# A change to a kernel

A Trainium2 kernel in Tile for eight cores. Each change is traced through the code before it is run; then its result is given, and at the end why.

## The inputs

From the reference program:

~~~python
kernel_name = 'mk_prb_d1_jaxref_r4_431418'
~~~

The reference program's inputs, by name, type and shape, before any split over the cores:

~~~text
L0_attn_hidden_states: bfloat16 [8, 512, 512]
L0_attn_w_q: bfloat16 [512, 512]
L0_attn_w_kv: bfloat16 [64, 512]
L0_attn_w_proj: bfloat16 [512, 512]
L0_attn_b_proj: bfloat16 [512]
L0_ffn_gate_w: bfloat16 [32, 512]
L0_ffn_gate_bias: bfloat16 [32]
L0_ffn_fc1_w: bfloat16 [256, 512]
L0_ffn_fc2_w: bfloat16 [512, 256]
L0_ffn_w1: bfloat16 [32, 256, 256]
L0_ffn_w2: bfloat16 [32, 256, 256]
L0_ffn_shared_up_w: bfloat16 [1024, 512]
L0_ffn_shared_down_w: bfloat16 [512, 1024]
~~~

## The kernel

This version passes the check below. Parts that the changes do not touch are left out, as marked.

~~~python
import numpy as np
import ml_dtypes
import concourse.tile as tile
import concourse.bass as bass
from concourse import mybir
from concourse.dve_ops import TENSOR_MUL_SAT, TENSOR_TENSOR_REDUCE_ADD_MIN
from concourse.libnrt import (PhysicalAddress, get_dma_mask_from_physical,
                              logical_to_physical_core_id)
F32 = mybir.dt.float32
BF = mybir.dt.bfloat16
FP16 = mybir.dt.float16
U16 = mybir.dt.uint16
U32 = mybir.dt.uint32
I32 = mybir.dt.int32
AF = mybir.ActivationFunctionType
ALU = mybir.AluOpType
AX = mybir.AxisListType
NBF = ml_dtypes.bfloat16
def input_shard_spec():
    return {"L0_attn_hidden_states": (("core_a", "core_b", "hbm"), None, None)}
def _tables():
    d = 32
# ... lines 23 to 31 left out
    cq, sq = np.cos(fr) * sc, np.sin(fr) * sc * sgn
# ... lines 33 to 36 left out
def kernel(tc, ins, outs):
    nc = tc.nc
    x = ins["L0_attn_hidden_states"][0]
    W = {k[3:]: v for k, v in ins.items()}
    of = outs[0].rearrange("b s f -> (b s) f")
    E = mybir.EngineType
# ... lines 43 to 59 left out
    with tc.sbuf_pool(name="s", bufs=1) as sp, tc.psum_pool(name="pa", bufs=1) as pa:
        def T(shape, dt, name, bufs=1, tag=None):
            return sp.tile(shape, dt, name=name, bufs=bufs, tag=tag or name)
        def PS(name, shape=(128, 512), dt=F32, tag="mm", bufs=None, pool=pa):
            bufs = bufs or {"mm": 2}.get(tag, 1)
            return pool.tile(list(shape), dt, name=name, tag=tag, bufs=bufs)
        man = tc.manual_schedule(engines={E.PE, E.Activation, E.DVE, E.SP, E.Pool})
        man.__enter__()
        def tload(dst, src):
            return nc.sync.dma_start_transpose(out=dst, in_=src)
        def loadT(name, src, cols, **kw):
            t = T([128, cols // 128, src.shape[0]], BF, name, **kw)
            tload(t[:], src)
            return t
# ... lines 74 to 104 left out
        w1T = [[T([128, 2, 1024], BF, f"w1T{g}{i}") for i in range(2)] for g in range(4)]
# ... lines 106 to 122 left out
        wl = wload()
        def wnext(n):
            for _ in range(n):
                next(wl, None)
# ... lines 127 to 159 left out
        GA = lambda name, shape, dt=F32: PS(name, shape, dt, tag="ga", bufs=2, pool=pb1)
# ... lines 161 to 173 left out
        def normv(b):
            if b < 2:
                nc.scalar.activation(xn[:, b, :], xs[:, b, :], AF.Identity, bias=nb[:, b:b + 1], scale=rs[:, b:b + 1])
            else:
                nc.vector.tensor_scalar(xn[:, b, :], xs[:, b, :], mv[:, b, 0:1], rs[:, b:b + 1],
                                        op0=ALU.subtract, op1=ALU.mult)
        def norm(b):
            if b < 2:
                normv(b)
            pt = PS(f"xt{b}", (128, 4, 128), BF, tag="q", bufs=2, pool=pb1)
            for c in range(4):
                nc.tensor.transpose(pt[:, c, :], xn[:, b, c * 128:(c + 1) * 128], idn)
            return pt
        xt = {}
# ... lines 188 to 205 left out
        upp = {}
        def up(i, tag, ev=True):
            p = upp[i] = PS(f"up{i}", tag=tag, pool=pa if tag != "pp" else psp)
            for c in range(4):
                nc.tensor.matmul(p[:], lhsT=upT[:, c, i * 128:(i + 1) * 128], rhs=xnT[:, c, :],
                                 start=(c == 0), stop=(c == 3))
            if ev:
                up_out(i)
        def up_out(i):
            p = upp[i]
            if i > 5:
                nc.vector.tensor_scalar(hs[:, i, :], p[:], 0.0, None, op0=ALU.max)
            else:
                nc.scalar.activation(hs[:, i, :], p[:], AF.Relu)
        def sq(i, dve):
            if dve:
                nc.vector.tensor_tensor(hs[:, i, :], hs[:, i, :], hs[:, i, :], ALU.mult)
            else:
                nc.scalar.activation(hs[:, i, :], hs[:, i, :], AF.Square)
        pk = PS("pk", (128, 4, 64), tag="mm")
        for b in range(4):
            for c in range(4):
                nc.tensor.matmul(pk[:, b, :], lhsT=xnT[:, c, b * 128:(b + 1) * 128], rhs=wkvT[:, c, :],
                                 start=(b == 0 and c == 0), stop=(b == 3 and c == 3), skip_group_check=True)
        kf = T([128, 4, 32], F32, "kf")
        nc.scalar.copy(kf[:], pk[:, :, 0:32])
        nc.scalar.copy(vaug[:, :, 0:32], pk[:, :, 32:64])
        pq, qf = {}, {}
        def qproj(b):
            pq[b] = PS(f"pq{b}", tag="q", pool=pb1, bufs=2)
            for c in range(4):
                nc.tensor.matmul(pq[b][:], lhsT=xnT[:, c, b * 128:(b + 1) * 128], rhs=wqT[:, c, :],
                                 start=(c == 0), stop=(c == 3))
            tag = "pb" if b in (0, 3) else "pT"
            qf[b] = T([128, 16, 32], BF if b < 3 else F32, f"qf{b}", 3, tag)
            nc.scalar.copy(qf[b][:].rearrange("p h d -> p (h d)"), pq[b][:])
        qproj(0)
# ... lines 243 to 256 left out
        pr = GA("pr", (128, 5, 4))
        nc.tensor.matmul(pr[:, 0:4, :], lhsT=tri, rhs=sel[:], start=True, stop=False, skip_group_check=True)
        for b in range(3):
            nc.tensor.matmul(pr[:, b + 1:4, :], lhsT=ones[:],
                             rhs=sel[:, b:b + 1, :].broadcast_to([128, 3 - b, 4]),
                             start=False, stop=False, skip_group_check=True)
        for b in range(4):
            nc.tensor.matmul(pr[:, 4, :], lhsT=ones[:], rhs=sel[:, b, :], start=False, stop=(b == 3),
                             skip_group_check=True)
        qproj(3)
        xlp = T([128, 512, 2], BF, "xlp")
        def xlat(l):
            p = PS(f"xl{l}", tag=f"y{l}")
            for c in range(4):
                nc.tensor.matmul(p[:], lhsT=fc1T[:, c, l * 128:(l + 1) * 128], rhs=xnT[:, c, :],
                                 start=(c == 0), stop=(c == 3))
            nc.scalar.copy(xlp[:, :, l], p[:])
# ... lines 274 to 285 left out
        def rotary_ops(b, eng):
            dt, tb = (BF, tabh) if b < 3 else (F32, tab)
            q1 = T([128, 16, 32], dt, f"q1{b}", 3, "t")
            q2 = T([128, 16, 32], dt, f"q2{b}", 3, "h")
            pv = qf[b]
            bc = lambda k, lo, hi: tb[:, b, k, lo:hi].unsqueeze(1).broadcast_to([128, 16, hi - lo])
            yield eng.tensor_tensor(q1[:], pv[:], bc(0, 0, 32), ALU.mult)
            yield eng.tensor_tensor(q2[:, :, 0:16], pv[:, :, 16:32], bc(1, 0, 16), ALU.mult)
            yield eng.tensor_tensor(q2[:, :, 16:32], pv[:, :, 0:16], bc(1, 16, 32), ALU.mult)
            yield eng.tensor_tensor(qk[b][:, 0:512].rearrange("p (h d) -> p h d", d=32), q1[:], q2[:], ALU.add)
        def rotary(b, eng):
            for _ in rotary_ops(b, eng):
                pass
        def flip(b):
            tload(qkT[:, b], qk[b][:])
        rotary(3, nc.gpsimd)
        regs, shp, py, hh = {}, {}, {}, {}
        def load_counts(*engines):
            for en in engines:
                _, regs[en] = nc.values_load_multi_w_load_instructions(
                    cnti[0:1, 0:4], engines=[en], min_val=1, max_val=512,
                    skip_runtime_bounds_check_because="counts of 512 tokens, at least 1")
        def shapes():
            for g in range(4):
                n_pe, n_act, n_dve = regs[E.PE][g], regs[E.Activation][g], regs[E.DVE][g]
                sp1, sp2 = nc.tensor.shape_register(2 * g), nc.tensor.shape_register(2 * g + 1)
                nc.tensor.move_shape([sp1, sp2], [[(1, n_pe)], [(2, n_pe)]])
                sa1, sa2, sa3 = (nc.scalar.shape_register(3 * g + i) for i in range(3))
                nc.scalar.move_shape([sa1, sa2, sa3], [[(1, n_act), (512, 2)], [(1, n_act)], [(2, n_act)]])
                sv = (nc.vector.shape_register(2 * g), nc.vector.shape_register(2 * g + 1))
                nc.vector.move_shape(list(sv), [[(1, n_dve)], [(2, n_dve)]])
                shp[g] = (sp1, sp2, sa1, sa2, sa3, sv)
        msb = T([128, 4, 32], F32, "msb")
        gneg = T([128, 4, 4], F32, "gneg")
# ... lines 320 to 325 left out
        ws = T([128, 4], F32, "ws")
        b16 = T([128, 16, 32], FP16, "b16", 6, "swb")
        a16 = T([128, 16, 16], FP16, "a16")
        a16r = T([128, 16, 8, 16], FP16, "a16r", 3, "pT")
# ... lines 330 to 347 left out
        nc.vector.scalar_tensor_tensor(cw[:], cw[:], 2.5, bce(ws[:]), op0=ALU.mult, op1=ALU.mult)
        nc.scalar.activation(cw[:], cw[:], AF.Ln, bias=epst[:, 1:2])
        for l in range(2):
            nc.scalar.activation(sw[:, l].rearrange("p b (g z) -> p b g z", g=4)[:, :, :, 0:4],
# ... lines 352 to 365 left out
        nc.vector.tensor_tensor(xpos[:].rearrange("p g b j -> p b g j"),
                                cht[:, 176:184].unsqueeze(1).unsqueeze(1).broadcast_to([128, 4, 4, 8]),
                                v[:].unsqueeze(3).broadcast_to([128, 4, 4, 8]), ALU.mult)
        pw = [PS(f"pw{l}", (128, 4, 128), BF, tag="mm") for l in range(2)]
        for l in range(2):
            for b in range(4):
                nc.tensor.transpose(pw[l][:, b, :], sw[:, l, b, :], idn)
            (nc.vector.tensor_copy, nc.scalar.copy)[l](swT[:, :, l], pw[l][:].rearrange("p b t -> p (b t)"))
        pi = GA("pi", (128, 128))
        for b in range(4):
            for g in range(4):
                nc.tensor.matmul(pi[:, g * 32:(g + 1) * 32],
                                 lhsT=a16r[:, b * 4 + g].rearrange("p a b -> p (a b)"),
                                 rhs=b16[:, b * 4 + g, :], start=(b == 0 and g == 0), stop=(b == 3 and g == 3),
                                 skip_group_check=True)
        qproj(1)
        qproj(2)
# ... lines 383 to 386 left out
        for _ in r0:
            pass
        flip(0)
        wnext(1)
        load_counts(E.PE, E.Activation)
        pc = GA("pc", (128, 128))
        nc.tensor.matmul(pc[:], lhsT=cht[:, 48:176], rhs=xpos[:].rearrange("p g b j -> p (g b j)"),
                         start=True, stop=True)
        up(0, "y0")
        up(1, "y1")
        nc.vector.tensor_scalar(cidx[:, :, 0:32], pc[:].rearrange("p (g c) -> p g c", g=4), 512.0, None, op0=ALU.add)
        rotary(1, nc.vector)
        flip(1)
        rotary(2, nc.vector)
        xg = T([128, 4, 516, 2], BF, "xg")
        swg = T([128, 516, 2], BF, "swg")
        nc.gpsimd.indirect_copy(out=swg[:].rearrange("p s l -> p (s l)").bitcast(F32),
                                data=swT[:].rearrange("p s l -> p (s l)").bitcast(F32),
                                idxs=idw[:, 0:33], i_know_this_is_slow=True)
        rw = [swg] + [T([128, 512, 2], BF, f"rw{a}") for a in range(1, 4)]
        for a in range(1, 4):
            nc.sync.dma_start(out=rw[a][0:128:32], in_=swg[a:128:32, 0:512, :])
        flip(2)
        flip(3)
        wnext(1)
        for g in range(4):
            nc.gpsimd.indirect_copy(out=xg[:, g].rearrange("p s l -> p (s l)").bitcast(F32),
                                    data=xlp[:].rearrange("p s l -> p (s l)").bitcast(F32),
                                    idxs=idx[:, g * 32:g * 32 + 33], i_know_this_is_slow=True)
        swb = []
        for g in range(4):
            for a in range(4):
                t = T([128, 512, 2], BF, f"swb{g}{a}", 6, "swb")
                nc.gpsimd.partition_broadcast(t[:].rearrange("p s l -> p (s l)"),
                                              rw[a][32 * g:32 * g + 1, 0:512, :].rearrange("p s l -> p (s l)"))
                swb.append(t)
        nc.gpsimd.tensor_tensor(warm[:], warm[:], warm[:], ALU.add)
        pb1_cm.__exit__(None, None, None)
        projT = T([128, 4, 512], BF, "projT", 1, "xnT")
        ps_cm = tc.psum_pool(name="pb2", bufs=1, reuse_waits="tile")
        psp = ps_cm.__enter__()
        on = T([128, 4, 512], BF, "on", 1, "xnon")
        oT = T([128, 4, 4, 128], BF, "oT", 1, "wqT")
        def bank(name, tag, shape=(128, 512), dt=F32):
            if tag == "s":
                return PS(name, shape, dt, "s", 3, psp)
            return PS(name, shape, dt, tag, pool=psp if tag == "pp" else pa)
        def scores(*units, tags=None):
            jobs = []
            for i, m in enumerate(units):
                B, j = bs[m // 4], m % 4
                nm = f"s{B.b}_{B.n}_{j}"
                B.ps[j] = bank(nm, tags[i] if tags else "y1" if B.late and j == 0 else "s")
                jobs.append([(B, j, u) for u in range(B.U)])
            for i in range(4):
                for job in jobs:
                    for B, j, u in job[i:i + 1]:
                        nk = B.nk
                        nc.tensor.matmul(B.ps[j][:, u * nk:(u + 1) * nk],
                                         lhsT=qkT[32 * j:32 * j + 32, B.b, B.n * B.U + u, :],
                                         rhs=qkT[32 * j:32 * j + 32, 0:B.b + 1, 4, :], start=True, stop=True)
        late = [0]
        class Batch:
            def __init__(self, b, n):
                self.b, self.n, self.nk = b, n, 128 * (b + 1)
                self.U = {0: 4, 1: 2, 2: 1, 3: 1}[b]
                self.late = b == 2
                self.ps, self.pbs, self.pTs, self.pfs = {}, {}, {}, {}
            def softmax(self, j):
                U, nk, b2 = self.U, self.nk, self.b == 2
                if not self.late and j == 0:
                    self.pb = T([128, U, 4, nk], BF, f"pb{self.b}{self.n}", 3, "pb")
                ms = []
                for u in range(U):
                    s1 = self.ps[j][:, u * nk:(u + 1) * nk]
                    nmx = T([128, 1], F32, f"nmx{self.b}{self.n}{u}{j}", 8, "nmx")
                    nc.vector.custom_op(TENSOR_TENSOR_REDUCE_ADD_MIN, out=s1, in0=s1,
                                        in1=cbt[:, 768 - nk:768], s0=3e38, s1=-1.0,
                                        accum_out=nmx[:])
                    ms.append((s1, nmx))
                    if u < U - 1 or b2:
                        yield
                if self.late:
                    pb = self.pbs[j] = T([128, 1, nk], BF, f"pb{self.b}{self.n}{j}", 3, "th"[late[0] % 2])
                    late[0] += 1
                else:
                    pb = self.pb[:, :, j, :]
                for u, (s1, nmx) in enumerate(ms):
                    nc.scalar.activation(pb[:, u, :], s1, AF.Exp, bias=nmx[:], scale=-1.0)
            def flip_pe(self, j, tag):
                p = self.pfs[j] = bank(f"fl{self.b}{self.n}{j}", tag, (128, 3, 128), BF)
                for kb in range(3):
                    nc.tensor.transpose(p[:, kb, :], self.pbs[j][:, 0, kb * 128:(kb + 1) * 128], idn)
            def flip_out(self, j, eng):
                if not self.pTs:
                    self.pT = T([128, 4, 3, 128], BF, f"pT{self.b}{self.n}", 1, ("w1T30", "w2T10", "w2T20", "w2T30")[self.n])
                t = self.pTs[j] = self.pT[:, j]
                eng(t, self.pfs[j][:])
            def flip(self):
                b, n, U = self.b, self.n, self.U
                self.pT = T([128, U * 4, b + 1, 128], BF, f"pT{b}{n}", 3, "pT")
                nc.sync.dma_start_transpose(out=self.pT[:].rearrange("p h k q -> p (h k) q"),
                                            in_=self.pb[:].rearrange("p u j k -> p (u j k)"))
            def av(self, w=0, heads=None, tag="pp"):
                b, n, U = self.b, self.n, self.U
                u0, u1 = 2 * w, min(2 * w + 2, U)
                nh = 4 * (u1 - u0)
                heads = range(nh) if heads is None else heads
                if heads[0] == 0:
                    self.po = bank(f"po{b}{n}{w}", tag, (128, nh, 33))
                po = self.po
                for h in heads:
                    for kb in range(b + 1):
                        nc.tensor.matmul(po[:, h, :], lhsT=self.pTs[h][:, kb, :] if self.late
                                         else self.pT[:, u0 * 4 + h, kb, :], rhs=vaug[:, kb, :],
                                         start=(h == 0 and kb == 0), stop=(h == nh - 1 and kb == b),
                                         skip_group_check=True)
            def av_out(self, w=0):
                b, n, U, po = self.b, self.n, self.U, self.po
                u0, u1 = 2 * w, min(2 * w + 2, U)
                nh = 4 * (u1 - u0)
                rc = T([128, 8], F32, f"rc{b}{n}{w}", 2, "rc")
                nc.vector.reciprocal(rc[:, 0:nh], po[:, :, 32])
                h0 = (n * U + u0) * 4
                nc.vector.tensor_tensor(
                    on[:, b, h0 * 32:(h0 + nh) * 32].rearrange("p (h d) -> p h d", d=32), po[:, :, 0:32],
                    rc[:, 0:nh].unsqueeze(2).broadcast_to([128, nh, 32]), ALU.mult)
            def out_t(self, cs, tag="pp"):
                b = self.b
                pt = self.pt = bank(f"ot{b}{self.n}", tag, (128, 4, 128), BF)
                for c in cs:
                    nc.tensor.transpose(pt[:, c, :], on[:, b, c * 128:(c + 1) * 128], idn)
            def out_c(self, cs):
                nc.scalar.copy(oT[:, self.b, cs[0]:cs[-1] + 1], self.pt[:, cs[0]:cs[-1] + 1, :])
        def ffn1(x_):
            g, e = divmod(x_, 8)
            sp1, sp2, sa1, sa2, sa3, sv = shp[g]
            o = (e % 4) * 256
            t = T([128, 2, 512], BF, f"t{x_}", 3, "t")
            h = hh[x_] = T([128, 2, 512], BF, f"h{x_}", 3, "h")
            for i in range(2):
                if i:
                    yield
                p = PS(f"u{x_}{i}")
                for l in range(2):
                    nc.tensor.matmul(p[:].shape_from_register(sp1),
                                     lhsT=w1T[g][e // 4][:, l, o + i * 128:o + i * 128 + 128],
                                     rhs=xg[:, g, 0:512, l].shape_from_register(sp2),
                                     start=(l == 0), stop=(l == 1))
                nc.vector.custom_op(TENSOR_MUL_SAT, out=t[:, i, :].shape_from_register(sv[0]),
                                    in0=p[:].shape_from_register(sv[0]),
                                    in1=swb[4 * g + e // 2][:, 0:512, e % 2].shape_from_register(sv[1]),
                                    s0=3e38, s1=0.0)
            nc.scalar.activation(h[:].shape_from_register(sa1), t[:].shape_from_register(sa1), AF.Square)
        def ffn2(x_):
            g, e = divmod(x_, 8)
            sp1, sp2, sa1, sa2, sa3, sv = shp[g]
            o = (e % 4) * 256
            if e == 0:
                py[g] = [PS(f"py{g}{l}", tag=f"y{l}") for l in range(2)]
            for l in range(2):
                for i in range(2):
                    nc.tensor.matmul(py[g][l][:].shape_from_register(sp1),
                                     lhsT=w2T[g][e // 4][:, i, o + l * 128:o + l * 128 + 128],
                                     rhs=hh[x_][:, i, :].shape_from_register(sp1),
                                     start=(e == 0 and i == 0), stop=(e == 7 and i == 1))
        def yout(g):
            sp1, sp2, sa1, sa2, sa3, sv = shp[g]
            nc.scalar.activation(yg[g][:, 0:512, 0].shape_from_register(sa3),
                                 py[g][0][:].shape_from_register(sa2), AF.Copy)
            if g < 3:
                nc.scalar.activation(yg[g][:, 0:512, 1].shape_from_register(sa3),
                                     py[g][1][:].shape_from_register(sa2), AF.Copy)
            else:
                nc.vector.tensor_copy(yg[g][:, 0:512, 1].shape_from_register(sv[1]),
                                      py[g][1][:].shape_from_register(sv[0]))
        acc = [T([128, 2, 512], F32, f"acc{i}", 1, f"w1T0{i}") for i in range(2)]
        dn = {}
        def down(b, part, parts=2):
            if part == 0:
                dn[b] = bank(f"dn{b}", "pp")
            p, w = dn[b], 8 // parts
            for c in range(w * part, w * part + w):
                nc.tensor.matmul(p[:], lhsT=hs[:, c, b * 128:(b + 1) * 128], rhs=downT[:, c, :],
                                 start=(c == 0), stop=(c == 7))
        def down_out(b):
            nc.vector.tensor_tensor(acc[b // 2][:, b % 2, :], dn[b][:], xs[:, b, :], ALU.add)
        def bias(b):
            nc.gpsimd.tensor_tensor(acc[b // 2][:, b % 2, :], acc[b // 2][:, b % 2, :], bpr[:], ALU.add)
        yab = T([128, 2, 516, 2], BF, "yab", 1, "b4")
        ylT = T([128, 512, 2], BF, "ylT", 1, "xlp")
        def gather(g):
            nc.gpsimd.indirect_copy(out=yab[:, g % 2].rearrange("p s l -> p (s l)").bitcast(F32),
                                    data=yg[g][:].rearrange("p s l -> p (s l)").bitcast(F32),
                                    idxs=cidx[:, g, 0:33], i_know_this_is_slow=True)
        def join(g):
            a = yab[:, 0, 0:512, :] if g == 1 else ylT[:]
            (nc.vector if g > 1 else nc.gpsimd).tensor_tensor(ylT[:], a, yab[:, g % 2, 0:512, :], ALU.add)
        outp = {}
        def proj(b, cs, tag=None, stop=False):
            first = tag is not None
            if first:
                outp[b] = bank(f"out{b}", tag)
            for c in cs:
                nc.tensor.matmul(outp[b][:], lhsT=oT[:, b, c, :], rhs=projT[:, c, :], start=(first and c == cs[0]),
                                 stop=(stop and c == cs[-1]))
        tok = T([128, 1], F32, "tok")
        gath = [[T([128, 8, 256] if b == 2 else [128, 4, 512], BF, f"gath{b}{i}", 1, t) for i, t in enumerate(ts)] for b, ts in enumerate((
            ("w1T10", "w1T11"), ("w2T00", "w2T01"), ("w1T20", "w1T21"), ("w2T11", "w2T21")))]
        order = (0, 1, 3, 2)
        def fc2(b, tag=None, stop=False):
            first = tag is not None
            if first:
                outp[b] = bank(f"out{b}", tag)
            for c in range(2):
                nc.tensor.matmul(outp[b][:], lhsT=ylT[:, b * 128:(b + 1) * 128, c], rhs=fc2T[:, c, :],
                                 start=(first and c == 0), stop=(stop and c == 1))
        def finish(b):
            nc.vector.tensor_tensor(xs[:, b, :], outp[b][:], acc[b // 2][:, b % 2, :],
                                    ALU.add)
            nc.sync.dma_start(out=of[b * 128:(b + 1) * 128, :], in_=xs[:, b, :])
        bs = [Batch(0, 0)] + [Batch(1, n) for n in range(2)] + [Batch(2, n) for n in range(4)] + \
             [Batch(3, n) for n in range(4)]
        ALL = (0, 1, 2, 3)
        def flip_pe(m, tag):
            bs[m // 4].flip_pe(m % 4, tag)
        def flip_out(m, eng):
            bs[m // 4].flip_out(m % 4, eng)
        def ttr(m):
            sms[m] = bs[m // 4].softmax(m % 4)
            next(sms[m])
        def ex(m):
            next(sms[m], None)
        sms = {}
        def step(m, k, mid=None):
            B, j = (-1, -1) if m is None else divmod(m, 4)
            sm = iter(()) if m is None else bs[B].softmax(j)
            f1 = iter(()) if k is None else ffn1(k)
            next(sm, None)
            if mid is not None:
                mid()
            next(f1, None)
            for _ in sm:
                pass
            for _ in f1:
                pass
            if j == 3 and not bs[B].late:
                bs[B].flip()
        scores(0, 1)
        up(2, "mm", False)
        step(0, None)
        up_out(2)
        up(3, "mm")
        up(4, "y0")
        scores(2, 3)
        step(1, None)
        load_counts(E.DVE)
        shapes()
        up(5, "y1")
        up(6, "pp", False)
        up(7, "y0", False)
        step(2, None)
        step(3, None)
        up_out(6)
        up_out(7)
        scores(28, 4)
        wnext(2)
        pe_, out_ = {}, {}
        for i, k in enumerate((14, 15, 19, 20, 23, 24, 28, 29)):
            pe_[k] = (lambda i=i: down((0, 1, 3, 2)[i // 2], i % 2))
            if i % 2:
                out_[k + 1] = (lambda i=i: down_out((0, 1, 3, 2)[i // 2]))
        def plan_av(k, B, w=0):
            pe_[k] = lambda: bs[B].av(w)
            out_[k + 1] = lambda: bs[B].av_out(w)
        plan_av(4, 0, 0)
        plan_av(6, 0, 1)
        pe_[8] = lambda: bs[0].out_t(ALL)
        out_[9] = lambda: bs[0].out_c(ALL)
        plan_av(10, 7)
        plan_av(17, 1)
        plan_av(21, 8)
        plan_av(26, 9)
        for k in range(32):
            c = k // 4
            m = (28 + 2 * c, 4 + c, 29 + 2 * c, None)[k % 4]
            early = k % 8 == 1 and k > 1
            if early:
                ffn2(k - 2)
                yout(k // 8 - 1)
            step(m, k, out_.get(k))
            if k == 0:
                scores(29)
            if m is None:
                if k < 31:
                    scores(30 + 2 * c, 5 + c, 31 + 2 * c)
                else:
                    scores(12, 13, 14, tags="sss")
                if k in (7, 11):
                    for i in range(k - 7, k - 3):
                        sq(i, i % 2 == 1)
            if k in pe_:
                pe_[k]()
            if k > 1 and not early:
                ffn2(k - 2)
            if k % 2 == 1:
                wnext(1)
            if k == 20:
                gather(0)
                gather(1)
                join(1)
                bias(0)
            if k == 28:
                gather(2)
                bias(1)
                bias(3)
            if k == 30:
                bias(2)
        wnext(30)
        ffn2(30)
        step(12, None)
        step(13, None)
        join(2)
        ffn2(31)
        yout(3)
        gather(3)
        nc.gpsimd.memset(tok[:], 0.0)
        scores(15, 16, tags=("mm", "s",))
        ttr(14)
        ttr(16)
        proj(0, (2, 3), tag="pp")
        ex(14)
        scores(17, 18, tags=("s", "y0",))
        proj(0, (0, 1))
        ex(16)
        bs[2].av(tag="y1")
        flip_pe(14, "s")
        ttr(17)
        join(3)
        ttr(18)
        flip_pe(12, "mm")
        ex(17)
        flip_pe(13, "s")
        flip_out(14, nc.scalar.copy)
        ex(18)
        ttr(15)
        flip_out(13, nc.scalar.copy)
        fc2(0, stop=True)
        bs[2].av_out()
        ex(15)
        finish(0)
        bs[10].av(tag="s")
        bs[10].av_out()
        flip_pe(16, "y0")
        flip_pe(18, "s")
        bs[2].out_t(ALL, "y1")
        scores(21, 22, tags=("s", "mm",))
        flip_out(12, nc.vector.tensor_copy)
        ttr(22)
        flip_out(16, nc.scalar.copy)
        flip_pe(17, "y0")
        bs[10].out_t(ALL, "pp")
        flip_out(18, nc.scalar.copy)
        ttr(21)
        bs[2].out_c(ALL)
        flip_pe(15, "mm")
        ex(22)
        scores(19, 20, tags=("s", "y1",))
        flip_out(17, nc.vector.tensor_copy)
        ex(21)
        fc2(1, tag="s")
        scores(27, tags=("mm",))
        flip_out(15, nc.vector.tensor_copy)
        ttr(20)
        ttr(27)
        proj(1, (2, 3))
        proj(1, (0, 1), stop=True)
        ttr(19)
        bs[10].out_c(ALL)
        scores(25, 26, tags=("y0", "s",))
        flip_pe(21, "mm")
        ex(20)
        ex(27)
        finish(1)
        flip_pe(20, "y1")
        ex(19)
        scores(23, 24, tags=("pp", "s",))
        bs[3].av(tag="s")
        ttr(25)
        flip_out(21, nc.scalar.copy)
        ex(25)
        flip_pe(22, "mm")
        fc2(3, tag="mm")
        flip_pe(19, "y0")
        ttr(23)
        ex(23)
        proj(3, (2, 3))
        ttr(26)
        ex(26)
        proj(3, (0, 1), stop=True)
        flip_out(22, nc.vector.tensor_copy)
        flip_pe(23, "s")
        ttr(24)
        flip_pe(25, "pp")
        flip_out(19, nc.vector.tensor_copy)
        flip_out(20, nc.scalar.copy)
        ex(24)
        bs[3].av_out()
        finish(3)
        flip_pe(27, "y1")
# ... lines 797 to 799 left out
        flip_pe(24, "mm")
        bs[5].av(tag="s")
        flip_out(26, nc.scalar.copy)
        flip_out(27, nc.vector.tensor_copy)
        flip_out(24, nc.vector.tensor_copy)
        bs[4].av(tag="s")
        bs[5].av_out()
        bs[6].av(0, (0, 1, 2), "s")
        bs[6].av(0, (3,))
        bs[3].out_t((0,), "mm")
        bs[5].out_t((2,), "mm")
        bs[4].av_out()
        bs[3].out_c((0,))
        fc2(2, tag="y0")
        bs[5].out_c((2,))
        bs[4].out_t((1,), "mm")
        bs[4].out_c((1,))
        proj(2, (2,))
        bs[6].av_out()
        bs[6].out_t((3,), "mm")
        proj(2, (0,))
        proj(2, (1,))
        bs[6].out_c((3,))
        proj(2, (3,), stop=True)
        for half in (slice(0, 256), slice(256, 512)):
            nc.vector.tensor_tensor(xs[:, 2, half], outp[2][:, half], acc[1][:, 0, half], ALU.add)
# ... lines 826 to 829 left out
        with tc.collective(replica_groups=[list(range(8))], shared_outs=allg + [tok[:]], sems=5) as cc:
            for arm in tc.SwitchCoreId([E.Pool], n=512):
                rank = arm.logical % 8
                root = logical_to_physical_core_id(arm.logical - rank, arm.node_id_4 & 1, trn_type="TRN2")
                if rank:
                    pad = PhysicalAddress.from_phys(root, node_id=arm.node_id_4)
                    mask = get_dma_mask_from_physical(arm.pa.phys, root)
                    send = lambda dst, src, b: cc.remote_dma(dst, src, remote_sem=cc.sems[b], pid=pad.pnc,
                                                             routing_id=pad.rid, dma_engine_mask=mask)
                    for b in order[:3]:
                        send(gath[b][rank // 4][:, rank % 4, :], xs[:, b, :], b)
                    for i in range(2):
                        send(gath[2][i][:, rank, :], xs[:, 2, 256 * i:256 * i + 256], (2, 4)[i])
                else:
                    tot = 0
                    cc.wait_entry_barrier(synchronizes=allg)
# ... lines 846 to 858 left out
~~~

## The check

Each version is built for the chip and then run in the instruction-level simulator with its race detector on. The run must end, and the outputs must be finite and agree with the reference within bounds. A version can fail by a data race, a semaphore race, a deadlock, NaN or inf, wrong values, a read of memory that it has not written, or a refusal by the build. The simulator fills memory that was never written with NaN and refuses most reads of bytes that still belong to an earlier tile. Tile gives a tile its slot at its first write; tiles of one tag take their slots in the order in which the code first writes them, while other ready work may be reordered; a deadlock over slots is found when the kernel is built. The race detector takes semaphore waits and drains, with what follows from them, as order. Queue order serves between TensorE's matmuls and transposes, except in the row-tile case below; on another engine it does not order a compute instruction's write after an earlier compute instruction's read, whatever the distance. It also counts as data races, when nothing orders them, two engines on one PSUM bank and 32-partition quadrant, reads included; two matmuls from different row tiles of one tiling mode into one bank and quadrant; and two Pool instructions in which different Q7 cores both read or both write the same 16 partitions, the cores being counted from each operand's start partition. A wait on an engine's compute instruction covers its earlier compute instructions. Most reads of SBUF or PSUM bytes last written under another tensor's name are refused, padding included.

## Change 1, to the kernel above

~~~diff
--- before.py
+++ after.py
@@ -451,11 +451,9 @@
                 self.b, self.n, self.nk = b, n, 128 * (b + 1)
                 self.U = {0: 4, 1: 2, 2: 1, 3: 1}[b]
                 self.late = b == 2
-                self.ps, self.pbs, self.pTs, self.pfs = {}, {}, {}, {}
+                self.ps, self.pbs, self.pTs, self.pfs, self.pb = {}, {}, {}, {}, None
             def softmax(self, j):
-                U, nk, b2 = self.U, self.nk, self.b == 2
-                if not self.late and j == 0:
-                    self.pb = T([128, U, 4, nk], BF, f"pb{self.b}{self.n}", 3, "pb")
+                U, nk = self.U, self.nk
                 ms = []
                 for u in range(U):
                     s1 = self.ps[j][:, u * nk:(u + 1) * nk]
@@ -464,12 +462,13 @@
                                         in1=cbt[:, 768 - nk:768], s0=3e38, s1=-1.0,
                                         accum_out=nmx[:])
                     ms.append((s1, nmx))
-                    if u < U - 1 or b2:
-                        yield
+                    yield
                 if self.late:
                     pb = self.pbs[j] = T([128, 1, nk], BF, f"pb{self.b}{self.n}{j}", 3, "th"[late[0] % 2])
                     late[0] += 1
                 else:
+                    if self.pb is None:
+                        self.pb = T([128, U, 4, nk], BF, f"pb{self.b}{self.n}", 3, "pb")
                     pb = self.pb[:, :, j, :]
                 for u, (s1, nmx) in enumerate(ms):
                     nc.scalar.activation(pb[:, u, :], s1, AF.Exp, bias=nmx[:], scale=-1.0)
@@ -518,26 +517,30 @@
                     nc.tensor.transpose(pt[:, c, :], on[:, b, c * 128:(c + 1) * 128], idn)
             def out_c(self, cs):
                 nc.scalar.copy(oT[:, self.b, cs[0]:cs[-1] + 1], self.pt[:, cs[0]:cs[-1] + 1, :])
-        def ffn1(x_):
+        pu, tt = {}, {}
+        def ffn_u(x_, i):
             g, e = divmod(x_, 8)
-            sp1, sp2, sa1, sa2, sa3, sv = shp[g]
+            sp1, sp2 = shp[g][:2]
             o = (e % 4) * 256
-            t = T([128, 2, 512], BF, f"t{x_}", 3, "t")
+            p = pu[x_, i] = PS(f"u{x_}{i}")
+            for l in range(2):
+                nc.tensor.matmul(p[:].shape_from_register(sp1),
+                                 lhsT=w1T[g][e // 4][:, l, o + i * 128:o + i * 128 + 128],
+                                 rhs=xg[:, g, 0:512, l].shape_from_register(sp2),
+                                 start=(l == 0), stop=(l == 1))
+        def ffn_t(x_, i):
+            g, e = divmod(x_, 8)
+            sv = shp[g][5]
+            if x_ not in tt:
+                tt[x_] = T([128, 2, 512], BF, f"t{x_}", 3, "t")
+            nc.vector.custom_op(TENSOR_MUL_SAT, out=tt[x_][:, i, :].shape_from_register(sv[0]),
+                                in0=pu[x_, i][:].shape_from_register(sv[0]),
+                                in1=swb[4 * g + e // 2][:, 0:512, e % 2].shape_from_register(sv[1]),
+                                s0=3e38, s1=0.0)
+        def ffn_h(x_):
+            sa1 = shp[x_ // 8][2]
             h = hh[x_] = T([128, 2, 512], BF, f"h{x_}", 3, "h")
-            for i in range(2):
-                if i:
-                    yield
-                p = PS(f"u{x_}{i}")
-                for l in range(2):
-                    nc.tensor.matmul(p[:].shape_from_register(sp1),
-                                     lhsT=w1T[g][e // 4][:, l, o + i * 128:o + i * 128 + 128],
-                                     rhs=xg[:, g, 0:512, l].shape_from_register(sp2),
-                                     start=(l == 0), stop=(l == 1))
-                nc.vector.custom_op(TENSOR_MUL_SAT, out=t[:, i, :].shape_from_register(sv[0]),
-                                    in0=p[:].shape_from_register(sv[0]),
-                                    in1=swb[4 * g + e // 2][:, 0:512, e % 2].shape_from_register(sv[1]),
-                                    s0=3e38, s1=0.0)
-            nc.scalar.activation(h[:].shape_from_register(sa1), t[:].shape_from_register(sa1), AF.Square)
+            nc.scalar.activation(h[:].shape_from_register(sa1), tt[x_][:].shape_from_register(sa1), AF.Square)
         def ffn2(x_):
             g, e = divmod(x_, 8)
             sp1, sp2, sa1, sa2, sa3, sv = shp[g]
@@ -613,101 +616,367 @@
         def flip_out(m, eng):
             bs[m // 4].flip_out(m % 4, eng)
         def ttr(m):
-            sms[m] = bs[m // 4].softmax(m % 4)
+            if m not in sms:
+                sms[m] = bs[m // 4].softmax(m % 4)
             next(sms[m])
         def ex(m):
-            next(sms[m], None)
+            for _ in sms[m]:
+                pass
         sms = {}
-        def step(m, k, mid=None):
-            B, j = (-1, -1) if m is None else divmod(m, 4)
-            sm = iter(()) if m is None else bs[B].softmax(j)
-            f1 = iter(()) if k is None else ffn1(k)
-            next(sm, None)
-            if mid is not None:
-                mid()
-            next(f1, None)
-            for _ in sm:
-                pass
-            for _ in f1:
-                pass
-            if j == 3 and not bs[B].late:
-                bs[B].flip()
+        def step(m):
+            ttr(m)
+            ex(m)
+            if m % 4 == 3:
+                bs[m // 4].flip()
         scores(0, 1)
         up(2, "mm", False)
-        step(0, None)
+        step(0)
         up_out(2)
         up(3, "mm")
         up(4, "y0")
         scores(2, 3)
-        step(1, None)
+        step(1)
         load_counts(E.DVE)
         shapes()
         up(5, "y1")
         up(6, "pp", False)
         up(7, "y0", False)
-        step(2, None)
-        step(3, None)
+        step(2)
+        step(3)
         up_out(6)
         up_out(7)
         scores(28, 4)
         wnext(2)
-        pe_, out_ = {}, {}
-        for i, k in enumerate((14, 15, 19, 20, 23, 24, 28, 29)):
-            pe_[k] = (lambda i=i: down((0, 1, 3, 2)[i // 2], i % 2))
-            if i % 2:
-                out_[k + 1] = (lambda i=i: down_out((0, 1, 3, 2)[i // 2]))
-        def plan_av(k, B, w=0):
-            pe_[k] = lambda: bs[B].av(w)
-            out_[k + 1] = lambda: bs[B].av_out(w)
-        plan_av(4, 0, 0)
-        plan_av(6, 0, 1)
-        pe_[8] = lambda: bs[0].out_t(ALL)
-        out_[9] = lambda: bs[0].out_c(ALL)
-        plan_av(10, 7)
-        plan_av(17, 1)
-        plan_av(21, 8)
-        plan_av(26, 9)
-        for k in range(32):
-            c = k // 4
-            m = (28 + 2 * c, 4 + c, 29 + 2 * c, None)[k % 4]
-            early = k % 8 == 1 and k > 1
-            if early:
-                ffn2(k - 2)
-                yout(k // 8 - 1)
-            step(m, k, out_.get(k))
-            if k == 0:
-                scores(29)
-            if m is None:
-                if k < 31:
-                    scores(30 + 2 * c, 5 + c, 31 + 2 * c)
-                else:
-                    scores(12, 13, 14, tags="sss")
-                if k in (7, 11):
-                    for i in range(k - 7, k - 3):
-                        sq(i, i % 2 == 1)
-            if k in pe_:
-                pe_[k]()
-            if k > 1 and not early:
-                ffn2(k - 2)
-            if k % 2 == 1:
-                wnext(1)
-            if k == 20:
-                gather(0)
-                gather(1)
-                join(1)
-                bias(0)
-            if k == 28:
-                gather(2)
-                bias(1)
-                bias(3)
-            if k == 30:
-                bias(2)
+        ffn_u(0, 0)
+        scores(29)
+        sq(3, True)
+        sq(5, True)
+        ffn_u(1, 0)
+        ffn_t(0, 0)
+        ffn_u(0, 1)
+        ffn_t(1, 0)
+        ffn_u(1, 1)
+        wnext(1)
+        ttr(4)
+        sq(2, False)
+        ffn_t(0, 1)
+        ffn_t(1, 1)
+        ffn_u(3, 0)
+        sq(0, False)
+        ffn_h(0)
+        ffn_u(2, 0)
+        ttr(29)
+        ffn_t(3, 0)
+        ffn2(0)
+        ffn_u(4, 1)
+        ttr(28)
+        ffn_h(1)
+        ffn_t(2, 0)
+        ex(29)
+        ttr(4)
+        ffn_u(2, 1)
+        bs[0].av(0)
+        ffn_t(4, 1)
+        ffn_u(3, 1)
+        wnext(1)
+        ex(28)
+        ffn_t(2, 1)
+        ex(4)
+        bs[0].av_out(0)
+        ffn_u(4, 0)
+        ffn_h(2)
+        wnext(1)
+        ffn_t(3, 1)
+        ffn_t(4, 0)
+        scores(30, 5, 31)
+        ffn2(1)
+        ttr(5)
+        ffn_u(5, 0)
+        ffn_u(7, 1)
+        ffn2(2)
+        ttr(5)
+        ttr(31)
+        ffn_h(3)
+        ffn_h(4)
+        ffn_t(5, 0)
+        bs[0].av(1)
+        ffn_t(7, 1)
+        ffn_u(6, 1)
+        ffn_u(5, 1)
+        wnext(1)
+        ttr(30)
+        ffn_t(6, 1)
+        ffn2(3)
+        ffn_t(5, 1)
+        bs[0].av_out(1)
+        ex(5)
+        ffn_u(6, 0)
+        ex(31)
+        ex(30)
+        ffn_h(5)
+        ffn_t(6, 0)
+        sq(4, False)
+        ffn_u(8, 0)
+        ffn_t(8, 0)
+        scores(32, 6, 33)
+        bs[0].out_t(ALL)
+        wnext(1)
+        ttr(32)
+        ffn_u(7, 0)
+        ffn_u(8, 1)
+        ttr(6)
+        ffn_t(7, 0)
+        ffn_t(8, 1)
+        ttr(33)
+        ffn2(4)
+        ffn2(5)
+        ffn_h(6)
+        ex(32)
+        ffn_u(9, 0)
+        ffn_h(7)
+        ffn_t(9, 0)
+        ffn_u(10, 0)
+        ffn2(6)
+        ffn_h(8)
+        ex(33)
+        ffn_u(10, 1)
+        ffn_t(10, 0)
+        ffn_u(9, 1)
+        ttr(6)
+        ffn_t(10, 1)
+        ffn2(7)
+        ffn_t(9, 1)
+        ex(6)
+        ffn_u(11, 0)
+        ffn_u(11, 1)
+        wnext(1)
+        ffn_t(11, 0)
+        scores(34, 7, 35)
+        sq(1, True)
+        ffn_t(11, 1)
+        bs[7].flip()
+        yout(0)
+        ffn_u(12, 1)
+        ffn2(8)
+        ffn_u(13, 0)
+        ffn_h(9)
+        ffn_t(12, 1)
+        ffn_u(13, 1)
+        ttr(7)
+        wnext(1)
+        ffn_h(10)
+        ffn2(9)
+        ffn_t(13, 0)
+        ffn_u(12, 0)
+        ffn_t(13, 1)
+        ttr(7)
+        ffn_u(14, 1)
+        ffn_h(11)
+        ffn2(10)
+        ffn_t(12, 0)
+        ffn_u(14, 0)
+        bs[0].out_c(ALL)
+        ffn_t(14, 1)
+        ttr(34)
+        ffn_u(15, 1)
+        bs[7].av(0)
+        ffn2(11)
+        ffn_t(14, 0)
+        ex(7)
+        ffn_u(15, 0)
+        ffn_h(12)
+        wnext(1)
+        ffn_h(14)
+        bs[7].av_out(0)
+        ffn_h(13)
+        ffn_t(15, 1)
+        ttr(35)
+        ex(34)
+        ffn2(12)
+        sq(7, True)
+        ex(35)
+        ffn_u(16, 1)
+        sq(6, False)
+        wnext(1)
+        down(0, 0)
+        ffn_t(16, 1)
+        scores(36, 8, 37)
+        ffn_t(15, 0)
+        down(0, 1)
+        wnext(1)
+        ttr(37)
+        ffn_u(16, 0)
+        ttr(8)
+        ffn_u(17, 1)
+        ffn2(13)
+        bs[1].flip()
+        ffn_h(15)
+        ttr(8)
+        ex(8)
+        ffn_t(16, 0)
+        ffn_u(18, 0)
+        ffn_t(17, 1)
+        ffn2(14)
+        down_out(0)
+        ex(37)
+        ttr(36)
+        ffn_u(19, 1)
+        bs[1].av(0)
+        ffn_t(18, 0)
+        ffn2(15)
+        ffn_h(16)
+        ffn_u(17, 0)
+        ffn_t(19, 1)
+        ex(36)
+        ffn_u(18, 1)
+        bs[1].av_out(0)
+        ffn_t(17, 0)
+        scores(38, 9, 39)
+        wnext(1)
+        ffn_t(18, 1)
+        ffn_h(17)
+        ffn_u(19, 0)
+        ttr(9)
+        down(1, 0)
+        ffn_u(20, 1)
+        ffn_t(19, 0)
+        ffn_u(20, 0)
+        ttr(38)
+        yout(1)
+        wnext(1)
+        bs[8].flip()
+        ttr(39)
+        ffn_t(20, 1)
+        ffn2(16)
+        ffn_h(18)
+        ex(38)
+        down(1, 1)
+        ffn_t(20, 0)
+        ffn_h(19)
+        ttr(9)
+        ffn_u(21, 0)
+        ex(39)
+        ffn_u(22, 1)
+        ffn_t(21, 0)
+        ffn2(17)
+        ffn2(18)
+        ffn_u(21, 1)
+        ex(9)
+        ffn_t(22, 1)
+        ffn_u(22, 0)
+        scores(40, 10, 41)
+        ffn2(19)
+        down_out(1)
+        ffn_h(20)
+        ffn_t(21, 1)
+        ffn_t(22, 0)
+        ttr(40)
+        ffn_u(24, 0)
+        ffn_u(23, 0)
+        ffn_h(21)
+        wnext(1)
+        bs[8].av(0)
+        bs[9].flip()
+        ffn_t(24, 0)
+        ffn2(20)
+        ffn_t(23, 0)
+        bs[8].av_out(0)
+        ffn_u(23, 1)
+        ffn2(21)
+        ffn_u(24, 1)
+        ttr(41)
+        down(3, 0)
+        ffn_t(23, 1)
+        ffn_h(22)
+        ttr(10)
+        ffn_u(25, 1)
+        ffn_h(23)
+        ffn_t(24, 1)
+        ffn_u(25, 0)
+        ttr(10)
+        wnext(1)
+        down(3, 1)
+        ffn_t(25, 1)
+        gather(0)
+        gather(1)
+        join(1)
+        bias(0)
+        ffn_u(26, 0)
+        ffn2(22)
+        ffn_t(25, 0)
+        ex(41)
+        ffn2(23)
+        ffn_h(24)
+        ffn_u(26, 1)
+        ex(10)
+        ex(40)
+        ffn_t(26, 0)
+        ffn_u(27, 0)
+        down_out(3)
+        ffn_t(26, 1)
+        yout(2)
+        scores(42, 11, 43)
+        ffn_t(27, 0)
+        gather(2)
+        bias(1)
+        bias(3)
+        bs[9].av(0)
+        ffn_h(25)
+        ffn_u(27, 1)
+        ffn_h(26)
+        ttr(11)
+        ffn2(24)
+        ttr(11)
+        ffn_t(27, 1)
+        ttr(42)
+        ffn_u(28, 1)
+        ex(11)
+        ffn2(25)
+        ffn_u(29, 1)
+        ffn_t(28, 1)
+        ffn_u(29, 0)
+        ffn2(26)
+        ttr(43)
+        ffn_t(29, 1)
+        ffn_h(27)
+        ffn_u(28, 0)
+        ffn_t(29, 0)
+        ex(42)
+        bs[9].av_out(0)
+        wnext(1)
+        ffn_t(28, 0)
+        ex(43)
+        scores(12, 13, 14, tags="sss")
+        ffn_u(30, 0)
+        ffn_h(28)
+        ffn2(27)
+        ffn_t(30, 0)
+        ffn_u(30, 1)
+        ffn_h(29)
+        ttr(12)
+        ffn_t(30, 1)
+        ffn_u(31, 0)
+        ffn2(28)
+        ffn_u(31, 1)
+        ffn2(29)
+        ffn_t(31, 0)
+        ffn_h(30)
+        ffn2(30)
+        bs[2].flip()
+        ex(12)
+        bs[10].flip()
+        ffn_t(31, 1)
+        ffn_h(31)
+        ttr(13)
+        ffn2(31)
+        join(2)
+        down(2, 0)
+        down(2, 1)
+        down_out(2)
+        bias(2)
+        wnext(1)
+        ex(13)
         wnext(30)
-        ffn2(30)
-        step(12, None)
-        step(13, None)
-        join(2)
-        ffn2(31)
         yout(3)
         gather(3)
         nc.gpsimd.memset(tok[:], 0.0)
~~~

### Trace

1. Hunks in order.
 - `Batch.__init__`/`softmax`: `self.pb` starts as None. Every unit now yields after its `custom_op`. The "pb" tile (3 slots) is made at the first Exp.
 - `ffn1` becomes `ffn_u` (PE, PSUM tag "mm", 2 slots), `ffn_t` (DVE, tag "t", 3 slots) and `ffn_h` (ACT, tag "h", 3 slots), with dicts `pu` and `tt`.
 - `ttr`/`ex`/`step`: generators are kept in `sms`, and `ex` exhausts them.
 - The 32-trip loop becomes a flat list that moves `sq`, `wnext`, `av`, `down`, `gather`, `bias`, `yout`, `flip` and `scores`.

2. Generators. The list has two each for 4, 5, 6, 7, 8, 9, 10 and 11. Units 28 to 43 (U=1) have one each. `step(0)` with U=4 calls `ttr` once, then `for _ in sms[m]` runs the other three and the Exps. Could a `next` run off the end? None is called after an `ex`. The printed tail calls are for late units, where one yield existed before as well.

3. "mm", two slots: is any third `ffn_u` written while two earlier tiles are still unread in code order?
 - Start: u00, u10, t00, u01, t10, u11, t01, t11; then u30, u20, t30, u4.1, t20, u2.1, t4.1, u3.1, t2.1, u4.0, t3.1, t4.0. Never more than two open.
 - Middle: u14.1, t12.0, u14.0, t14.1, u15.1, t14.0, u15.0, t15.1, u16.1, t16.1, t15.0. Here 15.0 outlives 16.1, but no new tile comes before both are read.
 - Through 23 to 26: u23.1, u24.1, t23.1, u25.1, t24.1, u25.0, t25.1, u26.0, t25.0, u26.1, t26.0, u27.0, t26.1, t27.0. Two at most.
 - Last: u30.0, t, u30.1, t, u31.0, u31.1, t31.0, t31.1.
 So each slot's freeing read stands earlier in the code than the next writer.

4. "t", three slots. Does each `ffn_h` follow both halves? Tested: h0 after t01, h7 after t7.0, h12 after t12.0, h15 after t15.0, h28 after t28.0, h31 after t31.1. All do, so no half is read unwritten. `ex(12)` then takes "t" after t31, in the slot of t29, freed by `ffn_h(29)`.

5. "h", three slots. h12, h14, h13 are open together; `ffn2(12)` precedes h15. h17, h18, h19 are open; `ffn2(17..19)` precede h20. h24 to h26 are open; `ffn2(24..26)` precede h27. `ex(13)` takes the slot of h29, read by `ffn2(29)`.

6. Accumulators in "y0"/"y1". `ffn2` stays in the order 0 to 31, so `start=(e == 0 ...)` and `stop=(e == 7 ...)` hold. `yout(0)` lies between `ffn2(7)` and `ffn2(8)`, `yout(1)` between 15 and 16, `yout(2)` between 23 and 24. Does `scores(28, 4)` hold "y1" at `ffn2(0)`? Unit 28 is bs[7] = Batch(3, 0), and `late = b == 2` is false, so it uses "s".

7. Score banks, "s" with three slots. (30, 5, 31) follows `ex` of 29, 28, 4; (32, 6, 33) follows 5, 31, 30; (34, 7, 35) follows 32, 33, 6; (36, 8, 37) follows 7, 34, 35; (38, 9, 39) follows 8, 37, 36; (40, 10, 41) follows 38, 39, 9; (42, 11, 43) follows 41, 10, 40; (12, 13, 14) follows 11, 42, 43. "nmx" has at most four or five open out of 8.

8. "pp", one slot: up 6, av 0, av 1, `out_t`, bs7, down 0, bs1, down 1, bs8, down 3, bs9, down 2, then proj(0). Each reader is ahead of the next writer; the widest gap is `bs[0].out_c(ALL)`, which still precedes `bs[7].av(0)`.

9. "pb" and "pT". pb order is bs0, bs7, bs1, bs8, bs2, bs9, bs10; bs2's `ex(8)` follows `bs[7].flip()`, bs9's `ex(37)` follows `bs[1].flip()`, and bs10's `ex(41)` follows `bs[8].flip()`. Every flip follows the four `ex` of its batch: bs9 after 36 to 39, bs2 after 8 to 11, bs10 after 40 to 43. pT holds at most bs2 and bs10 at the tail. All these transposes are issued from SP, a single stream; the Trainium skill's page on DMA warns only of two transposing streams in flight.

10. `hs` and `down`. Squares are 3, 5, 2, 0, 4, 1, 7, 6, each once, all before `down(0, 0)`. `down_out(0)` writes acc[0] over w1T00 long after u3; `down_out(3)` writes acc[1] over w1T01 after u7. Each `bias(b)` follows its `down_out(b)`.

11. Pool. "swb" has six slots, and broadcasts precede their readers in code, so Pool waits on DVE. The `ffn_t` order strays by at most one broadcast tile (`ffn_t(7, 1)` before `ffn_t(5, 1)`), well inside six, so no cycle forms. `gather(0)` and `gather(1)` follow `yout(1)`; `gather(2)` follows `yout(2)` and `join(1)`; `join(2)` comes after it.

12. Weights. Loop `wnext` counts, new against old: at u8 4/4, u12 6/6, u16 8/8, u20 11/10, u24 12/12, u28 14/14; `ffn2(0)` 1/1, `ffn2(4)` 5/3, `ffn2(16)` 12/9, `ffn2(28)` 15/15; `down(0, 0)` 9/7. One drops: `ffn_u(4, 1)` reads w1T01 after one, where the loop had two. Which item that is lies in `wload`, partly left out, so the printed lines do not decide. At least four loads, plus those in left-out lines, precede the loop, and `ffn2(0)` already needed w2T00 after one more, so w1T01 coming as late as that second one is unlikely.

13. PSUM sharing. Units in one bank are read by DVE and then ACT only in `ex`, after all `ttr` of that unit; Tile serialises same-bank pairs between two engines and makes the waits anew. No hand-made semaphore moved. Shape registers: `shp[g][:2]`, `[5]` and `[2]` are the former sp1/sp2, sv and sa1, on the same engines.

14. Weighing. The code order is itself a valid order for every slot checked, except the Pool waits of step 11, which resolve. The riskiest new access is `ffn_u(4, 1)` on w1T01, not closed by a printed line but probable. The riskiest slot, "t" for x=9, is closed by `ffn_h(6)`. The forecast is a pass.

Verdict before the run: it passes the check (chance of passing: 85 in 100).

### Result

The version passed the check.

## Why change 1 passed

A near version deadlocked:

~~~text
concourse.bass_interp.DeadlockException: Deadlock detected!
Tile pb201_1589 (needed by I-1590, InstActivation from kernel.py::474) is waiting for a slot of tag 't' of pool 's' (bufs=3); all of that tag's slots are held by t29_1553, t30_1583, t31_1578.
If the tiles on a line above must be live at the same time, raise bufs= for their tag or give some of them another tag.
Core 0, ins I-1596, InstActivation from kernel.py::543 deadlocked waiting for instruction I-1590, InstActivation from kernel.py::474 to start in instruction I-1596
Core 0, ins I-1598, InstActivation from kernel.py::543 deadlocked waiting for instruction I-1596, InstActivation from kernel.py::543 to start in instruction I-1598
[cut]
~~~

From that version to this one:

~~~diff
--- before.py
+++ after.py
@@ -648,334 +648,334 @@
         scores(28, 4)
         wnext(2)
+        ffn_u(0, 0)
+        scores(29)
+        sq(3, True)
+        sq(5, True)
+        ffn_u(1, 0)
+        ffn_t(0, 0)
         ffn_u(0, 1)
+        ffn_t(1, 0)
+        ffn_u(1, 1)
+        wnext(1)
+        ttr(4)
+        sq(2, False)
         ffn_t(0, 1)
-        ffn_u(1, 0)
-        ffn_t(1, 0)
-        ffn_u(0, 0)
-        sq(6, False)
-        wnext(1)
+        ffn_t(1, 1)
+        ffn_u(3, 0)
+        sq(0, False)
+        ffn_h(0)
+        ffn_u(2, 0)
+        ttr(29)
+        ffn_t(3, 0)
+        ffn2(0)
+        ffn_u(4, 1)
         ttr(28)
-        ffn_t(0, 0)
-        sq(2, False)
-        scores(29)
-        ffn_u(1, 1)
-        ffn_u(2, 0)
-        ffn_t(1, 1)
-        ffn_h(0)
-        ffn_u(3, 0)
-        ex(28)
-        ttr(29)
         ffn_h(1)
         ffn_t(2, 0)
-        ffn2(0)
-        ffn_u(4, 0)
-        wnext(1)
-        ffn_t(3, 0)
-        ffn_u(2, 1)
         ex(29)
         ttr(4)
+        ffn_u(2, 1)
         bs[0].av(0)
-        ffn_t(4, 0)
+        ffn_t(4, 1)
+        ffn_u(3, 1)
+        wnext(1)
+        ex(28)
         ffn_t(2, 1)
-        ffn_u(3, 1)
-        ttr(4)
-        ffn_u(4, 1)
-        ffn_t(3, 1)
-        wnext(1)
-        ffn_t(4, 1)
-        ffn_h(2)
-        wnext(1)
         ex(4)
         bs[0].av_out(0)
+        ffn_u(4, 0)
+        ffn_h(2)
+        wnext(1)
+        ffn_t(3, 1)
+        ffn_t(4, 0)
+        scores(30, 5, 31)
+        ffn2(1)
+        ttr(5)
+        ffn_u(5, 0)
+        ffn_u(7, 1)
+        ffn2(2)
+        ttr(5)
+        ttr(31)
         ffn_h(3)
-        ffn2(1)
-        ffn_u(5, 0)
+        ffn_h(4)
+        ffn_t(5, 0)
+        bs[0].av(1)
+        ffn_t(7, 1)
+        ffn_u(6, 1)
         ffn_u(5, 1)
-        ffn_t(5, 0)
-        sq(3, True)
-        scores(30, 5, 31)
+        wnext(1)
+        ttr(30)
+        ffn_t(6, 1)
+        ffn2(3)
         ffn_t(5, 1)
+        bs[0].av_out(1)
+        ex(5)
         ffn_u(6, 0)
-        ffn2(2)
-        ttr(31)
-        wnext(1)
-        ffn_h(4)
+        ex(31)
+        ex(30)
+        ffn_h(5)
         ffn_t(6, 0)
-        ffn_h(5)
-        ex(31)
-        ffn2(3)
-        ttr(30)
+        sq(4, False)
+        ffn_u(8, 0)
+        ffn_t(8, 0)
+        scores(32, 6, 33)
+        bs[0].out_t(ALL)
+        wnext(1)
+        ttr(32)
         ffn_u(7, 0)
-        ffn_u(6, 1)
+        ffn_u(8, 1)
+        ttr(6)
         ffn_t(7, 0)
-        ffn_t(6, 1)
-        ttr(5)
-        ex(30)
+        ffn_t(8, 1)
+        ttr(33)
+        ffn2(4)
+        ffn2(5)
+        ffn_h(6)
+        ex(32)
+        ffn_u(9, 0)
+        ffn_h(7)
+        ffn_t(9, 0)
+        ffn_u(10, 0)
+        ffn2(6)
+        ffn_h(8)
+        ex(33)
+        ffn_u(10, 1)
+        ffn_t(10, 0)
+        ffn_u(9, 1)
+        ttr(6)
+        ffn_t(10, 1)
+        ffn2(7)
+        ffn_t(9, 1)
+        ex(6)
+        ffn_u(11, 0)
+        ffn_u(11, 1)
+        wnext(1)
+        ffn_t(11, 0)
+        scores(34, 7, 35)
+        sq(1, True)
+        ffn_t(11, 1)
         bs[7].flip()
-        ttr(5)
-        ffn2(4)
-        bs[0].av(1)
-        ffn_u(8, 1)
-        ffn_u(7, 1)
-        ffn_t(8, 1)
-        ffn2(5)
-        ffn_t(7, 1)
-        sq(0, False)
-        ffn_h(6)
-        ex(5)
+        yout(0)
+        ffn_u(12, 1)
+        ffn2(8)
+        ffn_u(13, 0)
+        ffn_h(9)
+        ffn_t(12, 1)
+        ffn_u(13, 1)
+        ttr(7)
+        wnext(1)
+        ffn_h(10)
+        ffn2(9)
+        ffn_t(13, 0)
+        ffn_u(12, 0)
+        ffn_t(13, 1)
+        ttr(7)
+        ffn_u(14, 1)
+        ffn_h(11)
+        ffn2(10)
+        ffn_t(12, 0)
+        ffn_u(14, 0)
+        bs[0].out_c(ALL)
+        ffn_t(14, 1)
+        ttr(34)
+        ffn_u(15, 1)
+        bs[7].av(0)
+        ffn2(11)
+        ffn_t(14, 0)
+        ex(7)
+        ffn_u(15, 0)
+        ffn_h(12)
+        wnext(1)
+        ffn_h(14)
+        bs[7].av_out(0)
+        ffn_h(13)
+        ffn_t(15, 1)
+        ttr(35)
+        ex(34)
+        ffn2(12)
         sq(7, True)
-        ffn_u(8, 0)
-        ffn_u(9, 1)
-        ffn_t(8, 0)
-        wnext(1)
-        ffn_t(9, 1)
-        ffn_h(7)
-        scores(32, 6, 33)
-        ffn_u(10, 1)
-        ffn_u(9, 0)
-        bs[0].av_out(1)
-        wnext(1)
-        ffn_t(10, 1)
-        ffn_h(8)
-        ffn2(6)
-        ffn_t(9, 0)
-        ffn2(7)
-        bs[0].out_t(ALL)
-        ttr(6)
-        ffn_u(10, 0)
-        ffn_h(9)
-        ttr(6)
-        ttr(32)
-        ffn_u(11, 1)
-        ffn_t(10, 0)
-        yout(0)
-        bs[0].out_c(ALL)
-        ffn2(8)
-        bs[7].av(0)
-        ffn_t(11, 1)
-        ttr(33)
-        ffn_u(12, 0)
-        sq(1, True)
-        ffn_u(11, 0)
-        ffn2(9)
-        ffn_t(12, 0)
-        bs[7].av_out(0)
-        ffn_t(11, 0)
-        ffn_u(12, 1)
-        ffn_t(12, 1)
-        ex(6)
-        ex(32)
-        ex(33)
-        scores(34, 7, 35)
-        ttr(7)
-        ffn_h(10)
-        ffn_h(12)
-        ffn_u(13, 0)
-        ffn_h(11)
-        ttr(7)
-        ttr(35)
+        ex(35)
+        ffn_u(16, 1)
+        sq(6, False)
+        wnext(1)
         down(0, 0)
-        ex(7)
-        ffn_t(13, 0)
-        ffn_u(14, 0)
-        ttr(34)
-        ex(35)
-        ffn2(10)
-        ffn_u(13, 1)
-        ffn_t(14, 0)
-        ffn2(11)
-        wnext(1)
-        ffn_u(15, 0)
-        ffn_t(13, 1)
-        sq(5, True)
-        ex(34)
-        ffn_u(14, 1)
-        ffn_h(13)
-        sq(4, False)
+        ffn_t(16, 1)
+        scores(36, 8, 37)
         ffn_t(15, 0)
-        scores(36, 8, 37)
-        ffn_t(14, 1)
-        ffn2(12)
-        ffn_h(14)
+        down(0, 1)
+        wnext(1)
+        ttr(37)
         ffn_u(16, 0)
-        ffn_u(15, 1)
+        ttr(8)
+        ffn_u(17, 1)
+        ffn2(13)
+        bs[1].flip()
+        ffn_h(15)
+        ttr(8)
+        ex(8)
+        ffn_t(16, 0)
+        ffn_u(18, 0)
+        ffn_t(17, 1)
+        ffn2(14)
+        down_out(0)
+        ex(37)
         ttr(36)
-        wnext(1)
-        bs[1].flip()
-        ttr(8)
-        ffn_t(15, 1)
-        ffn_t(16, 0)
-        down(0, 1)
+        ffn_u(19, 1)
+        bs[1].av(0)
+        ffn_t(18, 0)
+        ffn2(15)
+        ffn_h(16)
+        ffn_u(17, 0)
+        ffn_t(19, 1)
+        ex(36)
         ffn_u(18, 1)
-        ffn_u(18, 0)
-        ttr(37)
+        bs[1].av_out(0)
+        ffn_t(17, 0)
+        scores(38, 9, 39)
+        wnext(1)
         ffn_t(18, 1)
-        ex(36)
-        ffn2(13)
-        down_out(0)
-        ffn_u(16, 1)
-        ex(37)
-        ffn_h(15)
-        ffn2(14)
-        ffn_t(18, 0)
-        ttr(8)
-        ffn_t(16, 1)
-        ffn_u(17, 1)
-        ex(8)
-        ffn_t(17, 1)
-        ffn2(15)
-        ffn_u(17, 0)
-        ffn_u(19, 1)
-        ffn_h(16)
-        ffn_t(17, 0)
-        bs[1].av(0)
+        ffn_h(17)
+        ffn_u(19, 0)
+        ttr(9)
+        down(1, 0)
+        ffn_u(20, 1)
+        ffn_t(19, 0)
+        ffn_u(20, 0)
+        ttr(38)
         yout(1)
-        ffn_t(19, 1)
-        wnext(1)
+        wnext(1)
+        bs[8].flip()
+        ttr(39)
+        ffn_t(20, 1)
+        ffn2(16)
         ffn_h(18)
-        scores(38, 9, 39)
-        ffn_u(19, 0)
-        bs[1].av_out(0)
-        bs[8].flip()
-        ffn_u(20, 0)
-        ffn_t(19, 0)
-        ffn2(16)
-        ffn_h(17)
-        ttr(38)
-        down(1, 0)
-        wnext(1)
-        ttr(39)
-        ffn_u(20, 1)
+        ex(38)
+        down(1, 1)
+        ffn_t(20, 0)
         ffn_h(19)
-        ex(38)
-        ffn_t(20, 0)
         ttr(9)
-        ttr(9)
-        ffn_t(20, 1)
-        wnext(1)
-        down(1, 1)
+        ffn_u(21, 0)
         ex(39)
-        ffn_u(21, 0)
-        ex(9)
+        ffn_u(22, 1)
         ffn_t(21, 0)
         ffn2(17)
         ffn2(18)
         ffn_u(21, 1)
+        ex(9)
+        ffn_t(22, 1)
         ffn_u(22, 0)
+        scores(40, 10, 41)
+        ffn2(19)
         down_out(1)
-        ffn2(19)
+        ffn_h(20)
         ffn_t(21, 1)
+        ffn_t(22, 0)
+        ttr(40)
+        ffn_u(24, 0)
+        ffn_u(23, 0)
+        ffn_h(21)
+        wnext(1)
         bs[8].av(0)
-        ffn_u(22, 1)
-        scores(40, 10, 41)
-        ffn_t(22, 0)
-        ffn_u(23, 0)
-        bs[8].av_out(0)
-        ffn_h(20)
-        ffn_t(22, 1)
-        ffn_h(21)
+        bs[9].flip()
+        ffn_t(24, 0)
         ffn2(20)
         ffn_t(23, 0)
+        bs[8].av_out(0)
+        ffn_u(23, 1)
+        ffn2(21)
+        ffn_u(24, 1)
+        ttr(41)
+        down(3, 0)
+        ffn_t(23, 1)
+        ffn_h(22)
         ttr(10)
-        ffn_h(22)
-        ffn_u(24, 1)
+        ffn_u(25, 1)
+        ffn_h(23)
         ffn_t(24, 1)
-        bs[9].flip()
+        ffn_u(25, 0)
         ttr(10)
-        ttr(40)
-        ex(10)
+        wnext(1)
+        down(3, 1)
+        ffn_t(25, 1)
         gather(0)
         gather(1)
         join(1)
         bias(0)
-        ffn_u(24, 0)
-        down(3, 0)
-        ffn_t(24, 0)
-        ttr(41)
-        ffn_u(23, 1)
-        down(3, 1)
-        ffn_t(23, 1)
-        ffn2(21)
-        ffn_u(25, 0)
+        ffn_u(26, 0)
         ffn2(22)
-        ffn_u(25, 1)
+        ffn_t(25, 0)
+        ex(41)
+        ffn2(23)
+        ffn_h(24)
+        ffn_u(26, 1)
+        ex(10)
+        ex(40)
+        ffn_t(26, 0)
+        ffn_u(27, 0)
         down_out(3)
-        ffn_t(25, 0)
-        ffn_t(25, 1)
-        ex(40)
-        ex(41)
-        ffn_h(23)
-        ffn_h(24)
-        wnext(1)
-        bs[9].av(0)
-        ffn_u(26, 1)
+        ffn_t(26, 1)
+        yout(2)
         scores(42, 11, 43)
-        bs[9].av_out(0)
-        wnext(1)
-        ffn_h(25)
-        ffn2(23)
-        ffn_u(26, 0)
-        yout(2)
-        ffn_t(26, 1)
-        ffn_u(27, 1)
-        down(2, 0)
-        ttr(11)
-        ttr(11)
-        ffn_t(26, 0)
-        ffn_u(28, 1)
-        wnext(1)
+        ffn_t(27, 0)
         gather(2)
         bias(1)
         bias(3)
+        bs[9].av(0)
+        ffn_h(25)
+        ffn_u(27, 1)
+        ffn_h(26)
+        ttr(11)
+        ffn2(24)
+        ttr(11)
         ffn_t(27, 1)
         ttr(42)
+        ffn_u(28, 1)
+        ex(11)
+        ffn2(25)
+        ffn_u(29, 1)
+        ffn_t(28, 1)
+        ffn_u(29, 0)
+        ffn2(26)
+        ttr(43)
+        ffn_t(29, 1)
+        ffn_h(27)
         ffn_u(28, 0)
-        wnext(1)
-        ffn2(24)
-        ex(11)
-        ffn_t(28, 1)
-        ttr(43)
+        ffn_t(29, 0)
         ex(42)
+        bs[9].av_out(0)
+        wnext(1)
         ffn_t(28, 0)
-        ffn_h(26)
-        ffn_u(27, 0)
-        ffn_t(27, 0)
         ex(43)
-        ffn2(25)
-        ffn_h(27)
-        ffn_u(29, 1)
-        ffn_u(29, 0)
         scores(12, 13, 14, tags="sss")
-        ffn_t(29, 1)
-        ffn2(26)
+        ffn_u(30, 0)
         ffn_h(28)
-        ffn_t(29, 0)
+        ffn2(27)
+        ffn_t(30, 0)
+        ffn_u(30, 1)
+        ffn_h(29)
+        ttr(12)
+        ffn_t(30, 1)
+        ffn_u(31, 0)
+        ffn2(28)
+        ffn_u(31, 1)
+        ffn2(29)
+        ffn_t(31, 0)
+        ffn_h(30)
+        ffn2(30)
         bs[2].flip()
-        ffn_u(31, 0)
-        ffn_u(30, 1)
+        ex(12)
+        bs[10].flip()
+        ffn_t(31, 1)
+        ffn_h(31)
         ttr(13)
-        bs[10].flip()
-        ffn2(27)
-        ffn_t(31, 0)
-        ffn_u(30, 0)
-        ffn_t(30, 1)
-        ffn_u(31, 1)
-        ffn_t(30, 0)
-        ex(13)
-        ffn2(28)
-        ffn_h(29)
-        ffn_h(30)
-        ffn_t(31, 1)
-        ffn2(29)
-        ffn2(30)
-        ttr(12)
-        ffn_h(31)
-        ex(12)
-        wnext(30)
         ffn2(31)
+        join(2)
+        down(2, 0)
         down(2, 1)
-        join(2)
         down_out(2)
         bias(2)
+        wnext(1)
+        ex(13)
+        wnext(30)
         yout(3)
         gather(3)
~~~

The near version broke at the end of the list, where a late unit's Exp output borrows tag "t" (3 slots): `"th"[late[0] % 2]` gives "t" to the first late `ex` and "h" to the second.

In the near version `ex(13)` comes first, so `pb201` (batch 2, n 0, j 1, unit 13) takes "t". It stands before `ffn_h(29)`, `ffn_h(30)` and `ffn_h(31)`, while `ffn_t(29,1)`, `ffn_t(31,0)` and `ffn_t(30,1)` have already taken all three slots. The message names exactly these: held by t29, t30, t31. I-1590, the Exp, needs a slot. I-1596, an `ffn_h` Square (likely x 29), waits on ACT for I-1590 to start, and I-1598 waits for I-1596. The Squares that would free the slots queue behind the Exp.

In this version the list's "t" order ends 28, 29, 30, 31, then unit 12. `ffn_h(29)` stands before `ex(12)`, so t29's slot is free. `ex(13)` takes "h" in h29's slot, read by `ffn2(29)` earlier.

The rule comes from the message and the check's slot rule: where `tc.manual_schedule` keeps an engine in the written order, as here, the reader that frees a slot must precede the next taker on that engine.

On a chip. No chip run of this version is shown, and a pass in the simulator leaves that open.

The trace in hindsight. The forecast was right. Step 4 decided it: `ex(12)` "takes "t" after t31, in the slot of t29, freed by `ffn_h(29)`", the place where the near version deadlocked; step 5 closes its "h" twin, `ex(13)`.

Step 9 is false where it says the DMA page "warns only of two transposing streams in flight": that page also says to keep DMA transposes apart from remote writes arriving at or leaving the core. The slot counts of step 9 hold.

Step 12's `ffn_u(4, 1)` after one `wnext` instead of two rested on the left-out `wload` and a guess; the pass settles that doubt for the check. Step 14 named x=9 as the riskiest slot; `ffn_h(6)` does close it.

To carry over. When a hand-written schedule is reordered, list each shared tag's tiles in first-write order, including late borrowers such as a score tile in an FFN tag, and check that the read freeing each slot precedes the next taker on the same in-order engine.
